# A change to a kernel

A Trainium2 kernel in raw Bass. Each change is traced through the code before it is run; then its result is given, and at the end why.

## The inputs

From the reference program:

~~~python
kernel_name = 'mk_gnn_resnorm_d4_gnn_r64_f66bf6'
~~~

The reference program's inputs, by name, type and shape:

~~~text
x: float32 [100000, 64]
src: int32 [25000]
dst: int32 [25000]
edge_attr_3: float32 [25000, 3]
L0_gnn_Wd1: float32 [3, 64]
L0_gnn_bd1: float32 [64]
L0_gnn_g1: float32 [64]
L0_gnn_b1: float32 [64]
L0_gnn_Wd2: float32 [64, 64]
L0_gnn_bd2: float32 [64]
L0_gnn_g2: float32 [64]
L0_gnn_b2: float32 [64]
L0_gnn_W1: float32 [64, 64]
L0_gnn_W2: float32 [64, 64]
L0_gnn_W3: float32 [64, 64]
L1_gnn_W_l: float32 [64, 64]
L1_gnn_W_r: float32 [64, 64]
L1_gnn_b: float32 [64]
L1_gnn_gamma: float32 [64]
L1_gnn_beta: float32 [64]
L2_gnn_W: float32 [1, 128]
L2_gnn_b: float32 [1]
L3_gnn_W1: float32 [128, 64]
L3_gnn_b1: float32 [128]
L3_gnn_W2: float32 [128, 128]
L3_gnn_b2: float32 [128]
L3_gnn_W3: float32 [64, 128]
L3_gnn_b3: float32 [64]
~~~

## The kernel

This version passes the check below. Parts that the changes do not touch are left out, as marked.

~~~python
import math
import concourse.bass as bass
from concourse import mybir
from contextlib import ExitStack
F32 = mybir.dt.float32
I32 = mybir.dt.int32
BF16 = mybir.dt.bfloat16
F16 = mybir.dt.float16
ALU = mybir.AluOpType
ACT = mybir.ActivationFunctionType
AX = mybir.AxisListType.X
N = 100000
E = 25000
C = 64
H = 128
P = 128
CT = 4
CE = CT * P
ITERS = -(-E // (2 * CE))
EP = ITERS * 2 * CE
NT = EP // P
ST = 10
NODE_ROWS = 8
DN = P * NODE_ROWS
# ... lines 25 to 32 stand in the diff
NODE_PAIRS = D_FULL // 2 + 1
EPS = 1e-5
# ... lines 35 to 40 left out
    def sb(self, name, shape, dt=F32):
        return self.ctx.enter_context(self.nc.sbuf_tensor(name, shape, dt))
    def dram(self, name, shape, dt=F32):
        return self.nc.dram_tensor(name, shape, dt, kind="Internal").ap()
class Stage:
# ... lines 46 to 51 left out
    def sb(self, name, shape, dt=F32):
        return self.ctx.enter_context(self.nc.sbuf_tensor(f"{self.name}_{name}", shape, dt))
    def ps(self, name, shape, dt=F32):
        return self.ctx.enter_context(self.nc.psum_tensor(f"{self.name}_{name}", shape, dt))
    def sem(self, name):
        s = self.nc.alloc_semaphore(f"{self.name}_{name}")
        self.sems.append(s)
        return s
# ... lines 60 to 67 left out
def groups(ap, n):
    return ap.rearrange("p (n f) -> p n f", n=n)
def over(ap, f):
    return ap.unsqueeze(2).to_broadcast([ap.shape[0], ap.shape[1], f])
def row(ap, n):
    return ap.rearrange("(a n) -> a n", a=1)
def build(nc, a, out):
    ctx = ExitStack()
    with ctx:
# ... lines 77 to 80 left out
        k.last = k.sb("last", [P, NT])
# ... lines 82 to 86 left out
        k.dinv = k.sb("dinv", [P, NT])
# ... lines 88 to 134 left out
        update_stage(nc, k)
        with nc.sbuf_tensor("rows", [P, NT * C], F32) as k.rows, nc.sbuf_tensor("dot", [P, NT], F32) as k.dot:
# ... lines 137 to 144 stand in the diff
    v = ap[bass.ds(i, 1)]
    return v.rearrange("a p t f -> (a p) t f")
def index_stage(nc, k, a):
    Q = NT // 2
    with Stage(nc, "ix") as g:
        ends = g.sb("ends", [Q, 6, 2 * P], I32)
        endf = g.sb("endf", [Q, 6, 2 * P])
        told, fore, jump = (g.sb(n, [Q, 2 * P]) for n in ("told", "fore", "jump"))
        marked = g.sem("marked"); wanted_out = g.sem("wanted_out")
        count, cumf, unit, zero_q, root = (g.sb(n, [Q, 2 * P]) for n in ("count", "cumf", "unit", "zero_q", "root"))
        rest = g.sb("rest", [Q, 2 * P])
# ... lines 156 to 162 left out
        dsteps = g.sem("dsteps"); dturned = g.sem("dturned"); dlogs = g.sem("dlogs"); roots_out = g.sem("roots_out")
# ... lines 164 to 170 left out
        dstp = a["dstp"]
# ... lines 172 to 175 left out
                def load(dst, src):
                    sp.dma_start(dst, src).then_inc(loaded, 16)
                    n_loads.append(1)
# ... lines 179 to 368 left out
def reuse(eng, sem, value):
    if not (isinstance(value, int) and value == 0):
        eng.wait_ge(sem, value)
def last_of(j, b):
    return 2 * j + (b + 1)
# ... lines 374 to 707 left out
        self.nc, self.k, self.x, self.first, self.count = nc, k, x, first, count
        F = NODE_ROWS * C
# ... lines 710 to 713 left out
        self.st = [g.sb(f"nst{b}", [P, 3, NODE_ROWS]) for b in range(2)]
# ... lines 715 to 732 left out
    def sp_store(self, sp, i):
        for b in range(2):
            p = self.parts(i, b)
            sp.wait_ge(self.d["norm"], last_of(i, b))
            sp.dma_start(groups(node_rows(self.k.x1, 2 * i + (2 * self.first + b), p), NODE_ROWS // 2), self.twos(b, p))\
                .then_inc(self.x1_out[b], 16)
# ... lines 739 to 744 left out
    def stored(self, sp):
        rest = 1 if self.first + self.count == NODE_PAIRS else 0
        for b in range(2):
            sp.wait_ge(self.x1_out[b], 16 * self.count)
            sp.wait_ge(self.turned_out[b], 16 * (self.count - b * rest))
# ... lines 750 to 821 left out
def attention_stage(nc, k, a):
    with Stage(nc, "at") as g:
        pairs = lambda name, shape, dt=F32: [g.sb(f"{name}{b}", shape, dt) for b in range(2)]
# ... lines 825 to 837 left out
        Q = pairs("Q", [P, 2 * CT * C])
# ... lines 839 to 842 left out
        st = pairs("st", [P, 3, 2 * CT])
# ... lines 844 to 850 left out
        lane = NodeLane(nc, g, k, a["x"], 0, ITERS)
# ... lines 852 to 1147 left out
def ring_count(q, w, per):
    return per // 2 * q + (per // 2 if w else per)
def by_ring(eng, step):
    assert ITERS % 2 == 1
    for q in range(3):
        step(q, q % 2)
    with eng.Fori(0, ITERS // 2 - 1) as j:
        step(2 * j + 3, 1)
        step(2 * j + 4, 0)
# ... lines 1157 to 1163 left out
def again(q):
    return not isinstance(q, int) or q >= 2
# ... lines 1166 to 1177 left out
    def step(q, w, more=True):
# ... lines 1179 to 1199 left out
class DenseLane:
    def __init__(self, nc, g, k, n):
        G, F = NODE_ROWS, NODE_ROWS * C
        self.nc, self.k = nc, k
        sb = lambda name, shape: g.sb(f"{name}{n}", shape)
# ... lines 1205 to 1211 left out
        self.st = sb("st", [P, 8, G])
# ... lines 1213 to 1217 left out
        self.o_out = g.sem(f"o_out{n}")
# ... lines 1219 to 1222 left out
    def sp_load(self, sp, i, w, c):
        if not isinstance(i, int) or i >= 2:
            sp.wait_ge(self.e["mixed2"], i - 1)
        sp.dma_start(self.X[w][:, :], dense_rows(self.k.x1, c)).then_inc(self.x_in[w], 16)
        if not isinstance(c, int) or c < D_FULL:
            sp.dma_start(self.XF[w][:, :], one_block(self.k.x1T, c)).then_inc(self.xf_in[w], 16)
    def sp_store(self, sp, i, c, out):
        sp.wait_ge(self.e["norm4"], i + 1)
        sp.dma_start(dense_rows(out, c), self.O[:, :]).then_inc(self.o_out, 16)
# ... lines 1232 to 1243 left out
    def pe_product(self, pe, i, w, c):
# ... lines 1245 to 1252 left out
    def act_relu(self, act, i):
        e = self.e
        act.wait_ge(e["product"], i + 1)
        reuse(act, e["upright"], i)
        self.nc.scalar.activation(self.U[:, :], self.pY[:, :], ACT.Relu, bias=self.k.col[:, 7:8]).then_inc(e["relu"], 1)
    def act_square(self, act, i):
        e = self.e
        act.wait_ge(e["relu"], i + 1)
        reuse(act, e["sums"], i)
        self.nc.scalar.activation(self.Q[:, :], self.U[:, :], ACT.Square).then_inc(e["sq"], 1)
    def pe_sums(self, pe, i):
# ... lines 1264 to 1269 left out
    def dve_clamp(self, dve, i):
# ... lines 1271 to 1275 left out
    def pe_upright(self, pe, i):
# ... lines 1277 to 1282 left out
    def act_log(self, act, i):
        e, st, s = self.e, self.st, self.nc.scalar
        act.wait_ge(e["clamped"], i + 1)
        reuse(act, e["scaled"], i)
        s.activation(st[:, 1, :], st[:, 0, :], ACT.Ln, scale=2.0 ** 20).then_inc(e["ln"], 1)
    def act_inverse(self, act, i):
        e, st, s = self.e, self.st, self.nc.scalar
        act.wait_ge(e["ln"], i + 1)
        s.activation(st[:, 1, :], st[:, 1, :], ACT.Exp, scale=-0.5, bias=self.k.eps[:, 2:3]).then_inc(e["inv"], 1)
    def dve_scale(self, dve, i):
# ... lines 1293 to 1297 left out
    def dve_mix2(self, dve, i, w):
        e = self.e
        dve.wait_ge(e["scaled"], i + 1)
        reuse(dve, e["sq2"], i)
        self.nc.vector.tensor_tensor(self.Y[:, :], self.T[:, :], self.X[w][:, :], ALU.add).then_inc(e["mixed2"], 1)
    def act_square2(self, act, i):
        e = self.e
        act.wait_ge(e["mixed2"], i + 1)
        reuse(act, e["sumsq2"], i)
        self.nc.scalar.activation(self.R[:, :], self.Y[:, :], ACT.Square).then_inc(e["sq2"], 1)
    def dve_sumsq2(self, dve, i):
# ... lines 1309 to 1313 left out
    def act_log2(self, act, i):
        e, st, s = self.e, self.st, self.nc.scalar
# ... lines 1316 to 1319 left out
    def act_dev2(self, act, i):
        e, st, s = self.e, self.st, self.nc.scalar
        act.wait_ge(e["ln2"], i + 1)
        s.activation(st[:, 3, :], st[:, 3, :], ACT.Exp, scale=-0.5).then_inc(e["dev2"], 1)
    def dve_norm2(self, dve, i, w):
# ... lines 1325 to 1330 left out
    def pe_turn3(self, pe, i, w):
# ... lines 1332 to 1337 left out
    def act_flat3(self, act, i):
        e = self.e
        act.wait_ge(e["turned3"], i + 1)
        reuse(act, e["first"], i)
        self.nc.scalar.activation(self.UF[:, :], self.pH[:, 0, :], ACT.Copy).then_inc(e["flat3"], 1)
    def pe_first(self, pe, i):
# ... lines 1344 to 1348 left out
    def act_hidden(self, act, i):
# ... lines 1350 to 1354 left out
    def pe_second(self, pe, i):
        pe.wait_ge(self.e["hid"], i + 1)
        for h in range(2):
            s = self.nc.tensor.matmul(self.pH[:, h, :], self.k.w2[:, :], self.H1[:, h, :], start=True, stop=True)
        s.then_inc(self.e["second"], 1)
    def act_deeper(self, act, i):
# ... lines 1361 to 1365 left out
    def pe_third(self, pe, i):
# ... lines 1367 to 1372 left out
    def act_zflat(self, act, i):
# ... lines 1374 to 1378 left out
    def pe_zback(self, pe, i):
# ... lines 1380 to 1384 left out
    def dve_max(self, dve, i):
# ... lines 1386 to 1390 left out
    def dve_less(self, dve, i):
# ... lines 1392 to 1396 left out
    def act_exp(self, act, i):
        e = self.e
        act.wait_ge(e["less"], i + 1)
        self.nc.scalar.activation(self.E[:, :], self.E[:, :], ACT.Exp).then_inc(e["exp"], 1)
    def dve_esum(self, dve, i):
        e, v = self.e, self.nc.vector
        dve.wait_ge(e["exp"], i + 1)
        v.tensor_reduce(out=self.st[:, 5, :], in_=groups(self.E[:, :], NODE_ROWS), op=ALU.add, axis=AX)\
            .then_inc(e["esum"], 1)
    def dve_recip(self, dve, i):
        e, v = self.e, self.nc.vector
        dve.wait_ge(e["esum"], i + 1)
        v.reciprocal(self.st[:, 5, :], self.st[:, 5, :]).then_inc(e["erec"], 1)
    def dve_soft(self, dve, i):
        e, G = self.e, NODE_ROWS
        dve.wait_ge(e["erec"], i + 1)
        self.nc.vector.tensor_tensor(groups(self.E[:, :], G), groups(self.E[:, :], G), over(self.st[:, 5, :], C),
                                     ALU.mult).then_inc(e["soft"], 1)
    def dve_mix4(self, dve, i, w):
        e = self.e
        dve.wait_ge(e["soft"], i + 1)
        self.nc.vector.scalar_tensor_tensor(self.E[:, :], self.E[:, :], -1.0 / C, self.X3[w][:, :], ALU.add, ALU.add)\
            .then_inc(e["mixed4"], 1)
    def act_square4(self, act, i):
        e = self.e
        act.wait_ge(e["mixed4"], i + 1)
        reuse(act, e["sumsq4"], i)
        self.nc.scalar.activation(self.Q4[:, :], self.E[:, :], ACT.Square).then_inc(e["sq4"], 1)
    def dve_sumsq4(self, dve, i):
# ... lines 1426 to 1430 left out
    def act_log4(self, act, i):
        e, st, s = self.e, self.st, self.nc.scalar
        act.wait_ge(e["sumsq4"], i + 1)
        reuse(act, e["norm4"], i)
        s.activation(st[:, 7, :], st[:, 6, :], ACT.Ln, scale=1.0 / C, bias=self.k.eps[:, 0:1]).then_inc(e["ln4"], 1)
    def act_dev4(self, act, i):
        e, st, s = self.e, self.st, self.nc.scalar
        act.wait_ge(e["ln4"], i + 1)
        s.activation(st[:, 7, :], st[:, 7, :], ACT.Exp, scale=-0.5).then_inc(e["dev4"], 1)
    def dve_norm4(self, dve, i):
# ... lines 1441 to 1445 left out
class LaneOrder:
    def __init__(self, lane, first, count):
        self.lane, self.first, self.count = lane, first, count
    def of(self, q):
        return tuple(q - d if 0 <= q - d < self.count else None for d in range(3))
    def run(self, eng, step):
        last = self.count - 2 + self.count % 2
# ... lines 1453 to 1459 left out
    def run_queue(self, sp, step):
# ... lines 1461 to 1468 left out
    def load(self, sp, i, w):
        if not isinstance(i, int) or i < self.count:
            self.lane.sp_load(sp, i, w, i + self.first)
    def store(self, sp, i, out):
        if not isinstance(i, int) or 0 <= i < self.count:
# ... lines 1474 to 1479 stand in the diff
        for b in range(2):
            pool.wait_ge(sems["copied"][b], 16 * j)
            gp.tensor_copy(idx[b][:, :], k.pos[:, bass.ds((2 * j + b) * CT, CT)]).then_inc(sems["staged"], 1)
        for b in range(2):
            pool.wait_ge(sems["staged"], last_of(j, b))
            pool.wait_ge(sems["landed"][b], 16 * j + 16)
# ... lines 1486 to 1492 left out
def mean_stage(nc, k, a):
    with Stage(nc, "me") as g:
        pairs = lambda name, shape, dt=F32: [g.sb(f"{name}{b}", shape, dt) for b in range(2)]
        both = lambda name, shape, dt=F32: [pairs(f"{name}{w}", shape, dt) for w in range(2)]
        W = both("W", [P, CT * C])
        X = both("X", [P, CE])
# ... lines 1499 to 1506 left out
        count = NODE_PAIRS - first
        lane = NodeLane(nc, g, k, a["x"], first, count)
# ... lines 1509 to 1522 left out
        def beside(q):
# ... lines 1524 to 1717 left out
def update_stage(nc, k):
    Q2 = NT // 2
    G = 2 * CT
    with Stage(nc, "up") as g:
        pairs = lambda name, shape, dt=F32: [g.sb(f"{name}{b}", shape, dt) for b in range(2)]
        both = lambda name, shape, dt=F32: [pairs(f"{name}{w}", shape, dt) for w in range(2)]
        X = both("X", [P, CE])
# ... lines 1725 to 1727 left out
        Q = pairs("Q", [P, G * C])
# ... lines 1729 to 1733 left out
        st = pairs("st", [P, 5, G])
# ... lines 1735 to 1916 left out
                    v.tensor_tensor(Y[b][:, CT * C:], T[b][:, CT * C:], R[w][b][:, :], ALU.add).then_inc(e["mixed"], 1)
# ... lines 1918 to 1991 left out
def attention2_stage(nc, k):
    Q2 = NT // 2
    G = 2 * CT
    with Stage(nc, "a2") as g:
# ... lines 1996 to 2004 left out
        st = g.sb("st", [P, 2, G])
        more, ahead, behind, cumf, cumb, pre_f, pre_b, zero, lg, mf, mb, top, ex, sf, sb_, al = (
# ... lines 2007 to 2020 left out
        with nc.Block() as block:
            @block.sync
            def _(sp):
                def load(q, w, used=True):
                    if used:
                        sp.wait_ge(e["back"], q - 1)
                    sp.dma_start(groups(D[w][:, :], G), one(by_pair(k.d2), q)).then_inc(own_in[w], 16)
                def store(q, w):
                    sp.wait_ge(e["norm"], q + 1)
                    sp.dma_start(one(by_pair(k.x3), q), groups(X3[w][:, :], G)).then_inc(x3_out[w], 16)
                    sp.wait_ge(e["over"], q + 1)
                    sp.dma_start(one(by_pair(k.d3), q), groups(D3[w][:, :], G)).then_inc(d3_out[w], 16)
# ... lines 2033 to 2090 left out
                def step(q, r, w):
                    if q is not None:
                        turn(q, w)
                        back(q, w)
# ... lines 2095 to 2115 left out
            def _(dve):
# ... lines 2117 to 2199 left out
                def total(q, b):
# ... lines 2201 to 2205 left out
                def step(q, r, w):
# ... lines 2207 to 2215 left out
                    if r is not None:
# ... lines 2217 to 2219 left out
                        v.tensor_tensor(groups(X3[1 - w][:, :], G), groups(pB[1 - w][:, :], G), over(st[:, 1, :], C),
                                        ALU.mult).then_inc(e["norm"], 1)
                    if q is not None:
                        total(q, 1)
                    if r is not None:
                        dve.wait_ge(e["norm"], r + 1)
                        if not isinstance(r, int) or r >= 2:
                            dve.wait_ge(d3_out[1 - w], ring_uses(r, 1 - w, 16) - 16)
                        v.tensor_tensor(groups(D3[1 - w][:, :], G), groups(X3[1 - w][:, :], G),
                                        over(k.dinv[:, bass.ds(r * G, G)], C), ALU.mult).then_inc(e["over"], 1)
                by_step(dve, step)
def gcn1_stage(nc, k, out):
    with Stage(nc, "g1") as g:
        pairs = lambda name, shape, dt=F32: [g.sb(f"{name}{b}", shape, dt) for b in range(2)]
# ... lines 2234 to 2237 left out
        HS = pairs("HS", [P, CT * H])
        HD = pairs("HD", [P, CT * H])
# ... lines 2240 to 2246 stand in the diff
        e = {n: g.sem(n) for n in ("starts", "turned", "flat", "product_s", "summed", "product_d", "relu_s", "done_d")}
        with nc.Block() as block:
# ... lines 2249 to 2254 left out
            def _(sp):
# ... lines 2256 to 2267 left out
                def store(q):
# ... lines 2269 to 2393 left out
            def _(dve):
# ... lines 2395 to 2413 left out
                def step(q, w, x, y, z):
# ... lines 2415 to 2435 left out
                    if x is not None:
                        lane.dve_sumsq2(dve, x)
                    if z is not None:
                        lane.dve_norm4(dve, z)
                    done(q, 1)
# ... lines 2441 to 2447 stand in the diff
        W = both("W", [P, CT * H])
        D = both("D", [P, CT * H])
# ... lines 2450 to 2453 left out
        HS = pairs("HS", [P, CE])
        HD = pairs("HD", [P, CE])
# ... lines 2456 to 2463 stand in the diff
        e = {n: g.sem(n) for n in ("starts", "turned_s", "turned_d", "flat_s", "summed", "joined",
                                   "product_s", "product_d", "relu_s", "relu_d", "third_s", "third_d", "z_s", "z_d")}
        with nc.Block() as block:
# ... lines 2467 to 2472 left out
            def _(sp):
                def own_rows(q, w, used=True):
                    for b in range(2):
# ... lines 2476 to 2481 left out
                        sp.dma_start(rr[w][b][:, :], k.roots[:, bass.ds(i * CE, CE)]).then_inc(own_in[w][b], 16)
                def store(q):
# ... lines 2484 to 2488 left out
                            .then_inc(zd_out[b], 16)
                def step(q, w):
# ... lines 2491 to 2504 stand in the diff
            @block.tensor
            def _(pe):
                t = nc.tensor
                b2 = k.parts[:, H:2 * H]
                def turn_d(q, w, b):
                    pe.wait_ge(own_in[w][b], ring_count(q, w, 32))
# ... lines 2511 to 2514 left out
                def turn_s(q, w, b):
                    pe.wait_ge(got[w][b], ring_count(q, w, 16 * CT))
# ... lines 2517 to 2527 left out
                def third(q, b, h, pt, ready, done):
                    pe.wait_ge(e[ready], last_of(q, b))
                    for n in range(CT):
# ... lines 2531 to 2566 stand in the diff
                s.preload_act_table_set(LN_EXP)
# ... lines 2568 to 2578 left out
                def copy_s(q, b):
# ... lines 2580 to 2624 stand in the diff
                v.memset(S[1][:, :], 0.0).then_inc(e["starts"], 1)
                dve.wait_ge(e["starts"], 1)
                def scan(q, b):
                    at = bass.ds((2 * q + b) * CE, CE)
# ... lines 2629 to 2640 left out
                def scale(q, b):
                    dve.wait_ge(e["third_d"], last_of(q, b))
                    reuse(dve, zd_out[b], 16 * q)
# ... lines 2644 to 2679 stand in the diff
        W = both("W", [P, CE])
        X3 = both("X3", [P, CT * C])
        rr = both("rr", [9, CE], BF16)
        F = both("F", [P, CT * C])
        T = pairs("T", [P, CE])
        O = pairs("O", [P, CT * C])
        Q = pairs("Q", [P, CT * C])
        st = pairs("st", [P, 5, CT])
# ... lines 2688 to 2698 stand in the diff
                                   "esum", "erec", "soft", "mixed", "sq", "sumsq", "ln", "dev", "norm")}
        with nc.Block() as block:
            @block.gpsimd
            def _(pool):
                in_tables, in_out = pool.to_reg(2 * EP - 1), pool.to_reg(N - 1)
                def scatter(q, w):
# ... lines 2705 to 2710 stand in the diff
                            nc.gpsimd.indirect_dma_start(
                                out=out, out_offset=bass.IndirectOffsetOnAxis(ap=ways[w][:, c:c + 1], axis=0),
                                in_=F[w][b][:, t * C:(t + 1) * C], in_offset=None,
                                bounds_check=in_out, oob_is_err=False).then_inc(scattered[w][b], 16)
                        if b == 0 and not (isinstance(q, int) and q == ITERS - 1):
                            if not isinstance(q, int) or q >= 1:
                                for h in range(2):
                                    pool.wait_ge(scattered[1 - w][h], ring_count(q - 1, 1 - w, 16 * CT))
                            stage_columns(nc, ways, 1 - w, k.put, sent, q + 1)
# ... lines 2720 to 2726 stand in the diff
                    scatter(2 * j + 2, 0)
                scatter(ITERS - 2, 1)
                scatter(ITERS - 1, 0)
                for b in range(2):
                    pool.wait_ge(scattered[0][b], 16 * CT * (ITERS // 2 + 1))
                    pool.wait_ge(scattered[1][b], 16 * CT * (ITERS // 2))
            @block.sync
            def _(sp):
# ... lines 2735 to 2746 left out
                def rest(q, w):
                    for b in range(2):
                        if again(q):
                            sp.wait_ge(e["mixed"], 2 * q + (b - 3))
                        sp.dma_start(groups(X3[w][b][:, :], CT), one(by_chunk(k.x3), 2 * q + b))\
                            .then_inc(x3_in[w][b], 16)
                def step(q, w):
                    more = not isinstance(q, int) or q + 2 < ITERS
                    if more:
                        load(q + 2, w)
                    beside.load(sp, q + 2, w)
# ... lines 2758 to 2774 stand in the diff
                pe.wait_ge(e["starts"], 3)
                b3 = k.parts[:, 2 * H:2 * H + C]
                def turn(q, w, b):
                    pe.wait_ge(got[w][b], ring_count(q, w, 16 * CT))
                    pe.wait_ge(own_in[w][b], ring_count(q, w, 32))
# ... lines 2780 to 2784 left out
                def total(q, w, b):
# ... lines 2786 to 2795 left out
                def step(q, w, x, y, z):
# ... lines 2797 to 2808 left out
                    if y is not None:
                        lane.pe_second(pe, y)
                    total(q, w, 0)
                    if y is not None:
                        lane.pe_third(pe, y)
# ... lines 2814 to 2820 stand in the diff
                s.preload_act_table_set(LN_EXP)
# ... lines 2822 to 2825 left out
                def keep(q, b):
                    act.wait_ge(e["totals"], last_of(q, b))
                    s.activation(G3[:, bass.ds((2 * q + b) * (CT * C), CT * C)], pO[b][:, :], ACT.Copy)\
                        .then_inc(e["kept"], 1)
                def step(q, w, x, y, z):
# ... lines 2831 to 2853 left out
                    if z is not None:
                        lane.act_log4(act, z)
                        lane.act_dev4(act, z)
                    if x is not None:
                        lane.act_log2(act, x)
                    keep(q, 0)
# ... lines 2860 to 2881 stand in the diff
                O4 = lambda b: groups(O[b][:, :], CT)
# ... lines 2883 to 2896 left out
                def step(q, w, x, y, z):
# ... lines 2898 to 2912 left out
                    if z is not None:
                        lane.dve_sumsq4(dve, z)
                    if x is not None:
                        lane.dve_sumsq2(dve, x)
                    if z is not None:
# ... lines 2918 to 2962 stand in the diff
        a, b = DenseLane(nc, g, k, 0), DenseLane(nc, g, k, 1)
        W = g.sb("W", [P, G * C])
        V = [g.sb(f"V{h}", [P, CT * C]) for h in range(2)]
# ... lines 2966 to 2973 stand in the diff
            step(2, 1, 0, 0)
            with eng.Fori(0, pairs // 2 - 2) as j:
# ... lines 2976 to 2981 left out
        with nc.Block() as block:
            @block.gpsimd
            def _(pool):
                bound = pool.to_reg(2 * EP - 1)
                def keep(q, h):
                    pool.wait_ge(got[h], 16 * CT * q + 16 * CT)
                    nc.gpsimd.tensor_copy(k.rows[:, bass.ds(q * (G * C) + h * CT * C, CT * C)], V[h][:, :])\
                        .then_inc(kept[h], 1)
# ... lines 2990 to 3016 left out
                keep(ITERS - 1, 1)
# ... lines 3018 to 3030 stand in the diff
                    load(2 * j + 4, 0)
                    store(2 * j)
                    load(2 * j + 5, 1)
                    store(2 * j + 1)
# ... lines 3035 to 3037 left out
                sp.wait_ge(a.o_out, 16 * pairs)
                sp.wait_ge(b.o_out, 16 * pairs)
            @block.tensor
            def _(pe):
                def step(q, r, s, w):
# ... lines 3043 to 3050 stand in the diff
                        b.pe_zback(pe, s)
                        a.pe_zback(pe, s)
# ... lines 3053 to 3223 left out
~~~

## The check

Each version is built for the chip and then run in the instruction-level simulator with its race detector on. The run must end, and the outputs must be finite and agree with the reference within bounds. A version can fail by a data race, a semaphore race, a deadlock, NaN or inf, wrong values, a read of memory that it has not written, or a refusal by the build. The simulator fills memory that was never written with NaN and refuses most reads of bytes that still belong to an earlier tile.

## Change 1, to the kernel above

~~~diff
--- before.py
+++ after.py
@@ -25,8 +25,9 @@
 D_FULL = N // DN
 D_REST = (N - D_FULL * DN) // NODE_ROWS
 D_ITERS = D_FULL // 2
-BLOCKS_G1, BLOCKS_G2, BLOCKS_OU = 23, 22, 23
-BLOCKS_BESIDE = BLOCKS_G1 + BLOCKS_G2 + BLOCKS_OU
+BLOCKS_G1, BLOCKS_OU = 21, 47
+FIRST_OU = D_FULL - BLOCKS_OU
+FIRST_G1 = FIRST_OU - BLOCKS_G1
 NONE = 1 << 20
 BEFORE = P + 1
 QUARTER = -(-2 * ITERS // 4)
@@ -137,8 +138,8 @@
             dense_stage(nc, k, out)
             attention2_stage(nc, k)
         gcn1_stage(nc, k, out)
-        gcn2_stage(nc, k, out)
-        output_stage(nc, k, out)
+        gcn2_stage(nc, k)
+        output_stage(nc, k, a, out)
 def by_chunk(ap):
     return ap.rearrange("(i t p) f -> i p t f", t=CT, p=P)
 def one(ap, i):
@@ -1474,6 +1475,37 @@
             self.lane.sp_store(sp, i, i + self.first, out)
     def stored(self, eng):
         eng.wait_ge(self.lane.o_out, 16 * self.count)
+class LateOrder(LaneOrder):
+    def run_late(self, eng, step, late):
+        last = 2 * ITERS
+        assert ITERS % 2 == 1 and self.count % 2 == 1 and ITERS + 4 < self.count < last - 1
+        for q in range(3):
+            step(q, q % 2, *self.of(q))
+        with eng.Fori(0, (ITERS - 3) // 2) as j:
+            step(2 * j + 3, 1, 2 * j + 3, 2 * j + 2, 2 * j + 1)
+            step(2 * j + 4, 0, 2 * j + 4, 2 * j + 3, 2 * j + 2)
+        for q in range(ITERS, ITERS + 2):
+            late(q - ITERS, q % 2, *self.of(q))
+        with eng.Fori(0, (self.count - ITERS - 2) // 2) as j:
+            late(2 * j + 2, 1, 2 * j + (ITERS + 2), 2 * j + (ITERS + 1), 2 * j + ITERS)
+            late(2 * j + 3, 0, 2 * j + (ITERS + 3), 2 * j + (ITERS + 2), 2 * j + (ITERS + 1))
+        for q in range(self.count, last):
+            late(q - ITERS, q % 2, *self.of(q))
+    def queue_late(self, sp, step, late):
+        for q in range(2):
+            step(q, q)
+        with sp.Fori(0, (ITERS - 5) // 2) as j:
+            step(2 * j + 2, 0)
+            step(2 * j + 3, 1)
+        for q in range(ITERS - 3, ITERS):
+            step(q, q % 2)
+        for q in range(ITERS, ITERS + 2):
+            late(q, q % 2, q - ITERS)
+        with sp.Fori(0, (self.count - ITERS - 4) // 2) as j:
+            late(2 * j + (ITERS + 2), 1, 2 * j + 2)
+            late(2 * j + (ITERS + 3), 0, 2 * j + 3)
+        for q in range(self.count - 2, 2 * ITERS):
+            late(q, q % 2, q - ITERS)
 def override_rows(nc, pool, k, table, width, idx, landing, sems, trips, bound):
     gp = nc.gpsimd
     with pool.Fori(0, trips) as j:
@@ -2240,7 +2272,7 @@
         pA = [g.ps(f"pA{b}", [P, CE]) for b in range(2)]
         pB = [g.ps(f"pB{b}", [P, CT * H]) for b in range(2)]
         lane = DenseLane(nc, g, k, 7)
-        beside = LaneOrder(lane, 0, BLOCKS_G1)
+        beside = LaneOrder(lane, FIRST_G1, BLOCKS_G1)
         got, own_in = ([g.pair(f"{n}{w}_") for w in range(2)] for n in ("got", "own_in"))
         hs_out = g.pair("hs_out"); hd_out = g.pair("hd_out")
         cols = pairs("cols", [P, 2 * CT], I32); staged = g.sem("staged"); passed = g.sem("passed")
@@ -2441,7 +2473,7 @@
                     if x is not None:
                         lane.dve_norm2(dve, x, w)
                 beside.run(dve, step)
-def gcn2_stage(nc, k, out):
+def gcn2_stage(nc, k):
     with Stage(nc, "g2") as g:
         pairs = lambda name, shape, dt=F32: [g.sb(f"{name}{b}", shape, dt) for b in range(2)]
         both = lambda name, shape, dt=F32: [pairs(f"{name}{w}", shape, dt) for w in range(2)]
@@ -2456,8 +2488,6 @@
         Z = pairs("Z", [P, 2 * CT * C])
         pS = [g.ps(f"pS{b}", [P, CE]) for b in range(2)]
         pD = [g.ps(f"pD{b}", [P, CE]) for b in range(2)]
-        lane = DenseLane(nc, g, k, 7)
-        beside = LaneOrder(lane, BLOCKS_G1, BLOCKS_G2)
         got, own_in = ([g.pair(f"{n}{w}_") for w in range(2)] for n in ("got", "own_in"))
         zs_out = g.pair("zs_out"); zd_out = g.pair("zd_out")
         cols = pairs("cols", [P, 2 * CT], I32); staged = g.sem("staged"); passed = g.sem("passed")
@@ -2491,14 +2521,14 @@
                     more = not isinstance(q, int) or q + 2 < ITERS
                     if more:
                         own_rows(q + 2, w)
-                    beside.load(sp, q + 2, w)
                     store(q)
-                    beside.store(sp, q - 2, out)
                 for q in range(2):
                     own_rows(q, q, used=False)
-                    beside.load(sp, q, q)
-                beside.run_queue(sp, step)
-                beside.stored(sp)
+                with sp.Fori(0, ITERS // 2 - 1) as j:
+                    step(2 * j, 0)
+                    step(2 * j + 1, 1)
+                for q in range(ITERS - 3, ITERS):
+                    step(q, q % 2)
                 for b in range(2):
                     sp.wait_ge(zs_out[b], 16 * ITERS)
                     sp.wait_ge(zd_out[b], 16 * ITERS)
@@ -2531,36 +2561,20 @@
                         i = t.matmul(pt[b][:, n * C:n * C + C], h[b][:, n * P:n * P + P], k.w3[:, :],
                                      start=True, stop=True)
                     i.then_inc(e[done], 1)
-                def step(q, w, x, y, z):
-                    if x is not None:
-                        lane.pe_product(pe, x, w, None)
+                def step(q, w):
                     turn_s(q, w, 0)
                     turn_s(q, w, 1)
-                    if y is not None:
-                        lane.pe_turn3(pe, y, 1 - w)
                     turn_d(q, w, 0)
                     turn_d(q, w, 1)
                     second_s(q, 0)
-                    if y is not None:
-                        lane.pe_first(pe, y)
                     second_s(q, 1)
-                    if x is not None:
-                        lane.pe_sums(pe, x)
                     second_d(q, w, 0)
-                    if y is not None:
-                        lane.pe_second(pe, y)
-                    if x is not None:
-                        lane.pe_upright(pe, x)
                     third(q, 0, HS, pS, "relu_s", "third_s")
                     third(q, 1, HS, pS, "relu_s", "third_s")
                     second_d(q, w, 1)
-                    if y is not None:
-                        lane.pe_third(pe, y)
                     third(q, 0, HD, pD, "relu_d", "third_d")
                     third(q, 1, HD, pD, "relu_d", "third_d")
-                    if y is not None:
-                        lane.pe_zback(pe, y)
-                beside.run(pe, step)
+                by_ring(pe, step)
             @block.scalar
             def _(act):
                 s = nc.scalar
@@ -2580,45 +2594,16 @@
                     act.wait_ge(e["third_s"], last_of(q, b))
                     reuse(act, zs_out[b], 16 * q)
                     s.activation(Z[b][:, CT * C:], pS[b][:, 0:CT * C], ACT.Copy).then_inc(e["z_s"], 1)
-                def step(q, w, x, y, z):
-                    if x is not None:
-                        lane.act_relu(act, x)
+                def step(q, w):
                     flat(q, 0)
                     flat(q, 1)
-                    if y is not None:
-                        lane.act_flat3(act, y)
-                    if x is not None:
-                        lane.act_square(act, x)
-                    if y is not None:
-                        lane.act_hidden(act, y)
-                    if x is not None:
-                        lane.act_log(act, x)
                     relu_s(q, 0)
-                    if z is not None:
-                        lane.act_exp(act, z)
                     relu_s(q, 1)
-                    if x is not None:
-                        lane.act_inverse(act, x)
                     relu_d(q, 0)
-                    if y is not None:
-                        lane.act_deeper(act, y)
                     relu_d(q, 1)
-                    if z is not None:
-                        lane.act_square4(act, z)
-                    if x is not None:
-                        lane.act_square2(act, x)
-                    if y is not None:
-                        lane.act_zflat(act, y)
-                    if x is not None:
-                        lane.act_log2(act, x)
                     copy_s(q, 0)
                     copy_s(q, 1)
-                    if x is not None:
-                        lane.act_dev2(act, x)
-                    if z is not None:
-                        lane.act_log4(act, z)
-                        lane.act_dev4(act, z)
-                beside.run(act, step)
+                by_ring(act, step)
             @block.vector
             def _(dve):
                 v = nc.vector
@@ -2644,36 +2629,15 @@
                     v.tensor_tensor(groups(Z[b][:, 0:CT * C], CT), groups(pD[b][:, 0:CT * C], CT),
                                     over(k.dinv2[:, bass.ds((2 * q + b) * CT, CT)], C), ALU.mult)\
                         .then_inc(e["z_d"], 1)
-                def step(q, w, x, y, z):
+                def step(q, w):
                     scan(q, 0)
-                    if z is not None:
-                        lane.dve_max(dve, z)
                     join(q, 0)
                     scan(q, 1)
-                    if z is not None:
-                        lane.dve_less(dve, z)
                     join(q, 1)
-                    if x is not None:
-                        lane.dve_clamp(dve, x)
-                        lane.dve_scale(dve, x)
-                    if z is not None:
-                        lane.dve_esum(dve, z)
-                        lane.dve_recip(dve, z)
-                        lane.dve_soft(dve, z)
-                        lane.dve_mix4(dve, z, w)
-                    if x is not None:
-                        lane.dve_mix2(dve, x, w)
-                        lane.dve_sumsq2(dve, x)
-                    if z is not None:
-                        lane.dve_sumsq4(dve, z)
                     scale(q, 0)
                     scale(q, 1)
-                    if x is not None:
-                        lane.dve_norm2(dve, x, w)
-                    if z is not None:
-                        lane.dve_norm4(dve, z)
-                beside.run(dve, step)
-def output_stage(nc, k, out):
+                by_ring(dve, step)
+def output_stage(nc, k, a, out):
     with Stage(nc, "ou") as g:
         pairs = lambda name, shape, dt=F32: [g.sb(f"{name}{b}", shape, dt) for b in range(2)]
         both = lambda name, shape, dt=F32: [pairs(f"{name}{w}", shape, dt) for w in range(2)]
@@ -2688,11 +2652,15 @@
         twice = g.sb("twice", [P, C])
         G3 = g.sb("G3", [P, NT * C])
         cols = pairs("cols", [P, 2 * CT], I32); ways = pairs("ways", [P, 2 * CT], I32)
+        ends_of = g.sb("ends_of", [1, ITERS], I32)
+        share = g.sb("share", [1, ITERS])
+        needed = g.sb("needed", [1, ITERS], I32)
+        ends_in = g.sem("ends_in"); told = g.sem("told"); copied = g.sem("copied")
         staged = g.sem("staged"); sent = g.sem("sent"); passed = g.sem("passed")
         pA = [g.ps(f"pA{b}", [P, CE]) for b in range(2)]
         pO = [g.ps(f"pO{b}", [P, CT * C]) for b in range(2)]
         lane = DenseLane(nc, g, k, 7)
-        beside = LaneOrder(lane, BLOCKS_G1 + BLOCKS_G2, BLOCKS_OU)
+        beside = LateOrder(lane, FIRST_OU, BLOCKS_OU)
         got, own_in, x3_in, scattered = ([g.pair(f"{n}{w}_") for w in range(2)]
                                          for n in ("got", "own_in", "x3_in", "scattered"))
         e = {n: g.sem(n) for n in ("starts", "turned", "flat", "summed", "totals", "kept", "max", "less", "scaled", "exp",
@@ -2705,6 +2673,14 @@
                     pool.wait_ge(sent, q + 1)
                     for b in range(2):
                         pool.wait_ge(e["norm"], last_of(q, b))
+                        if again(q):
+                            pool.wait_ge(scattered[w][b], ring_count(q, w, 16 * CT) - 16 * CT)
+                        nc.gpsimd.tensor_copy(F[w][b][:, :], G3[:, bass.ds((2 * q + b) * (CT * C), CT * C)])\
+                            .then_inc(copied, 1)
+                    blocks = nc.gpsimd.value_load(needed[0:1, bass.ds(q, 1)], min_val=16, max_val=16 * BLOCKS_OU)
+                    pool.wait_ge(lane.o_out, blocks)
+                    for b in range(2):
+                        pool.wait_ge(copied, last_of(q, b))
                         pool.sem_inc(passed, 1)
                         for t in range(CT):
                             c = b * CT + t
@@ -2720,7 +2696,7 @@
                 gather_loop(nc, pool, k, cols, staged, passed, k.t5, lambda w, b, t: ends(W[w][b])[:, t, 0, :],
                             e["turned"], got, in_tables)
                 stage_columns(nc, ways, 0, k.put, sent, 0)
-                beside.stored(pool)
+                pool.wait_ge(told, 3)
                 scatter(0, 0)
                 with pool.Fori(0, ITERS // 2 - 1) as j:
                     scatter(2 * j + 1, 1)
@@ -2758,17 +2734,21 @@
                     if more:
                         row_in(q + 2, w)
                     beside.store(sp, q - 2, out)
+                def late(q, w, f):
+                    beside.load(sp, q + 2, w)
+                    if not isinstance(f, int) or f + 2 < ITERS:
+                        rest(f + 2, 1 - w)
+                    beside.store(sp, q - 2, out)
+                sp.dma_start(ends_of[:, :], a["dstp"][BEFORE:BEFORE + EP].rearrange("(a q e) -> a q e", a=1, q=ITERS)
+                             [:, :, 2 * CE - 1], allow_slow_non_contiguous=True).then_inc(ends_in, 16)
+                rest(0, 0)
+                rest(1, 1)
                 for q in range(2):
                     load(q, q, used=False)
                     row_in(q, q, used=False)
                     beside.load(sp, q, q)
-                beside.run_queue(sp, step)
-                rest(0, 0)
-                rest(1, 1)
-                with sp.Fori(0, ITERS // 2 - 1) as j:
-                    rest(2 * j + 2, 0)
-                    rest(2 * j + 3, 1)
-                rest(ITERS - 1, 0)
+                beside.queue_late(sp, step, late)
+                beside.stored(sp)
             @block.tensor
             def _(pe):
                 t = nc.tensor
@@ -2814,7 +2794,22 @@
                     total(q, w, 1)
                     if y is not None:
                         lane.pe_zback(pe, y)
-                beside.run(pe, step)
+                def late(f, w, x, y, z):
+                    if x is not None:
+                        lane.pe_product(pe, x, w, None)
+                    if y is not None:
+                        lane.pe_turn3(pe, y, 1 - w)
+                    if x is not None:
+                        lane.pe_sums(pe, x)
+                    if y is not None:
+                        lane.pe_first(pe, y)
+                    if x is not None:
+                        lane.pe_upright(pe, x)
+                    if y is not None:
+                        lane.pe_second(pe, y)
+                        lane.pe_third(pe, y)
+                        lane.pe_zback(pe, y)
+                beside.run_late(pe, step, late)
             @block.scalar
             def _(act):
                 s = nc.scalar
@@ -2860,22 +2855,53 @@
                     if x is not None:
                         lane.act_dev2(act, x)
                     keep(q, 1)
-                def finish(q, w):
-                    for b in range(2):
-                        act.wait_ge(e["scaled"], last_of(q, b))
+                def soft(f):
+                    for b in range(2):
+                        act.wait_ge(e["scaled"], last_of(f, b))
                         s.activation(O[b][:, :], O[b][:, :], ACT.Exp).then_inc(e["exp"], 1)
-                    for b in range(2):
-                        act.wait_ge(e["mixed"], last_of(q, b))
+                def squares(f):
+                    for b in range(2):
+                        act.wait_ge(e["mixed"], last_of(f, b))
                         s.activation(Q[b][:, :], O[b][:, :], ACT.Square).then_inc(e["sq"], 1)
-                    for b in range(2):
-                        act.wait_ge(e["sumsq"], last_of(q, b))
+                def spread(f):
+                    for b in range(2):
+                        act.wait_ge(e["sumsq"], last_of(f, b))
                         s.activation(st[b][:, 3, :], st[b][:, 3, :], ACT.Ln, scale=1.0 / C, bias=k.eps[:, 0:1])\
                             .then_inc(e["ln"], 1)
                     for b in range(2):
-                        act.wait_ge(e["ln"], last_of(q, b))
+                        act.wait_ge(e["ln"], last_of(f, b))
                         s.activation(st[b][:, 4, :], st[b][:, 3, :], ACT.Exp, scale=-0.5).then_inc(e["dev"], 1)
-                beside.run(act, step)
-                by_two(act, finish)
+                def late(f, w, x, y, z):
+                    if x is not None:
+                        lane.act_relu(act, x)
+                        lane.act_square(act, x)
+                    if y is not None:
+                        lane.act_flat3(act, y)
+                    if z is not None:
+                        lane.act_exp(act, z)
+                    soft(f)
+                    if y is not None:
+                        lane.act_hidden(act, y)
+                    if x is not None:
+                        lane.act_log(act, x)
+                        lane.act_inverse(act, x)
+                    if z is not None:
+                        lane.act_square4(act, z)
+                    if y is not None:
+                        lane.act_deeper(act, y)
+                    if x is not None:
+                        lane.act_square2(act, x)
+                    squares(f)
+                    if y is not None:
+                        lane.act_zflat(act, y)
+                    if z is not None:
+                        lane.act_log4(act, z)
+                        lane.act_dev4(act, z)
+                    if x is not None:
+                        lane.act_log2(act, x)
+                        lane.act_dev2(act, x)
+                    spread(f)
+                beside.run_late(act, step, late)
             @block.vector
             def _(dve):
                 v = nc.vector
@@ -2918,45 +2944,81 @@
                         lane.dve_norm4(dve, z)
                     if x is not None:
                         lane.dve_norm2(dve, x, w)
-                def finish(q, w):
-                    part = lambda b: groups(G3[:, bass.ds((2 * q + b) * (CT * C), CT * C)], CT)
-                    for b in range(2):
-                        dve.wait_ge(e["kept"], last_of(q, b))
-                        v.tensor_reduce(out=st[b][:, 0, :], in_=part(b), op=ALU.max, axis=AX).then_inc(e["max"], 1)
-                    for b in range(2):
-                        dve.wait_ge(e["max"], last_of(q, b))
-                        reuse(dve, e["norm"], 2 * q)
-                        v.tensor_tensor(O4(b), part(b), over(st[b][:, 0, :], C), ALU.subtract).then_inc(e["less"], 1)
-                    for b in range(2):
-                        dve.wait_ge(e["less"], last_of(q, b))
-                        v.tensor_tensor(O4(b), O4(b), over(k.dinv[:, bass.ds((2 * q + b) * CT, CT)], C),
+                part = lambda f, b: groups(G3[:, bass.ds((2 * f + b) * (CT * C), CT * C)], CT)
+                def top(f):
+                    for b in range(2):
+                        dve.wait_ge(e["kept"], last_of(f, b))
+                        v.tensor_reduce(out=st[b][:, 0, :], in_=part(f, b), op=ALU.max, axis=AX).then_inc(e["max"], 1)
+                    for b in range(2):
+                        dve.wait_ge(e["max"], last_of(f, b))
+                        reuse(dve, e["norm"], 2 * f)
+                        v.tensor_tensor(O4(b), part(f, b), over(st[b][:, 0, :], C), ALU.subtract).then_inc(e["less"], 1)
+                def by_degree(f):
+                    for b in range(2):
+                        dve.wait_ge(e["less"], last_of(f, b))
+                        v.tensor_tensor(O4(b), O4(b), over(k.dinv[:, bass.ds((2 * f + b) * CT, CT)], C),
                                         ALU.mult).then_inc(e["scaled"], 1)
-                    for b in range(2):
-                        dve.wait_ge(e["exp"], last_of(q, b))
+                def total(f):
+                    for b in range(2):
+                        dve.wait_ge(e["exp"], last_of(f, b))
                         v.tensor_reduce(out=st[b][:, 1, :], in_=O4(b), op=ALU.add, axis=AX).then_inc(e["esum"], 1)
                     for b in range(2):
-                        dve.wait_ge(e["esum"], last_of(q, b))
+                        dve.wait_ge(e["esum"], last_of(f, b))
                         v.reciprocal(st[b][:, 2, :], st[b][:, 1, :]).then_inc(e["erec"], 1)
-                    for b in range(2):
-                        dve.wait_ge(e["erec"], last_of(q, b))
+                def mix(f, w):
+                    for b in range(2):
+                        dve.wait_ge(e["erec"], last_of(f, b))
                         v.tensor_tensor(O4(b), O4(b), over(st[b][:, 2, :], C), ALU.mult).then_inc(e["soft"], 1)
                     for b in range(2):
-                        dve.wait_ge(e["soft"], last_of(q, b))
-                        dve.wait_ge(x3_in[w][b], ring_count(q, w, 16))
+                        dve.wait_ge(e["soft"], last_of(f, b))
+                        dve.wait_ge(x3_in[w][b], ring_count(f, w, 16))
                         v.scalar_tensor_tensor(O[b][:, :], O[b][:, :], -1.0 / C, X3[w][b][:, :], ALU.add, ALU.add)\
                             .then_inc(e["mixed"], 1)
-                    for b in range(2):
-                        dve.wait_ge(e["sq"], last_of(q, b))
+                def sumsq(f):
+                    for b in range(2):
+                        dve.wait_ge(e["sq"], last_of(f, b))
                         v.tensor_reduce(out=st[b][:, 3, :], in_=groups(Q[b][:, :], CT), op=ALU.add, axis=AX)\
                             .then_inc(e["sumsq"], 1)
-                    for b in range(2):
-                        dve.wait_ge(e["dev"], last_of(q, b))
-                        if again(q):
-                            dve.wait_ge(scattered[w][b], ring_count(q, w, 16 * CT) - 16 * CT)
-                        v.tensor_tensor(groups(F[w][b][:, :], CT), O4(b), over(st[b][:, 4, :], C), ALU.mult)\
-                            .then_inc(e["norm"], 1)
-                beside.run(dve, step)
-                by_two(dve, finish)
+                def norm(f):
+                    for b in range(2):
+                        dve.wait_ge(e["dev"], last_of(f, b))
+                        v.tensor_tensor(part(f, b), O4(b), over(st[b][:, 4, :], C), ALU.mult).then_inc(e["norm"], 1)
+                def late(f, w, x, y, z):
+                    if z is not None:
+                        lane.dve_max(dve, z)
+                        lane.dve_less(dve, z)
+                    top(f)
+                    if x is not None:
+                        lane.dve_clamp(dve, x)
+                    by_degree(f)
+                    if z is not None:
+                        lane.dve_esum(dve, z)
+                        lane.dve_recip(dve, z)
+                        lane.dve_soft(dve, z)
+                        lane.dve_mix4(dve, z, w)
+                    total(f)
+                    if x is not None:
+                        lane.dve_scale(dve, x)
+                        lane.dve_mix2(dve, x, w)
+                    mix(f, 1 - w)
+                    if z is not None:
+                        lane.dve_sumsq4(dve, z)
+                    if x is not None:
+                        lane.dve_sumsq2(dve, x)
+                    if z is not None:
+                        lane.dve_norm4(dve, z)
+                    sumsq(f)
+                    if x is not None:
+                        lane.dve_norm2(dve, x, w)
+                    norm(f)
+                dve.wait_ge(ends_in, 16)
+                v.tensor_scalar(share[:, :], ends_of[:, :], 16.0 / DN, 16.0 - 16.0 * FIRST_OU, ALU.mult, ALU.add)\
+                    .then_inc(told, 1)
+                dve.wait_ge(told, 1)
+                v.tensor_scalar(share[:, :], share[:, :], 16.0, 16.0 * BLOCKS_OU, ALU.max, ALU.min).then_inc(told, 1)
+                dve.wait_ge(told, 2)
+                v.tensor_copy(needed[:, :], share[:, :]).then_inc(told, 1)
+                beside.run_late(dve, step, late)
 def dense_stage(nc, k, out):
     G = NODE_ROWS
     with Stage(nc, "de") as g:
@@ -2966,8 +3028,10 @@
         cols = [g.sb(f"cols{w}", [P, G], I32) for w in range(2)]
         got, kept = g.pair("got"), g.pair("kept")
         staged = g.sem("staged"); passed = g.sem("passed"); weighed = g.sem("weighed"); dotted = g.sem("dotted")
-        pairs = (D_FULL + 1 - BLOCKS_BESIDE) // 2
-        assert (D_FULL + 1 - BLOCKS_BESIDE) % 2 == 0 and pairs % 2 == 1
+        pairs = (FIRST_G1 + 1) // 2
+        assert (FIRST_G1 + 1) % 2 == 0 and pairs % 2 == 1
+        def second(i):
+            return D_FULL if isinstance(i, int) and i == pairs - 1 else 2 * i + 1
         def run(eng, step):
             step(0, None, None, 0)
             step(1, 0, None, 1)
@@ -3018,13 +3082,11 @@
             @block.sync
             def _(sp):
                 def load(i, w):
-                    a.sp_load(sp, i, w, 2 * i + BLOCKS_BESIDE)
-                    b.sp_load(sp, i, w, 2 * i + (BLOCKS_BESIDE + 1))
+                    a.sp_load(sp, i, w, 2 * i)
+                    b.sp_load(sp, i, w, second(i))
                 def store(i):
-                    a.sp_store(sp, i, 2 * i + BLOCKS_BESIDE, out)
-                    if isinstance(i, int) and i == pairs - 1:
-                        sp.wait_ge(a.o_out, 16 * pairs)
-                    b.sp_store(sp, i, 2 * i + (BLOCKS_BESIDE + 1), out)
+                    a.sp_store(sp, i, 2 * i, out)
+                    b.sp_store(sp, i, second(i), out)
                 for i in range(4):
                     load(i, i % 2)
                 with sp.Fori(0, pairs // 2 - 2) as j:
@@ -3043,8 +3105,8 @@
                     if q is not None:
                         if isinstance(q, int) and q == pairs - 1:
                             b.pe_turn(pe, q, w)
-                        b.pe_product(pe, q, w, 2 * q + (BLOCKS_BESIDE + 1))
-                        a.pe_product(pe, q, w, 2 * q + BLOCKS_BESIDE)
+                        b.pe_product(pe, q, w, second(q))
+                        a.pe_product(pe, q, w, 2 * q)
                     if r is not None:
                         b.pe_turn3(pe, r, 1 - w)
                     if s is not None:
~~~

### Trace

**Step 1. The hunks, in order.**
- Constants: `BLOCKS_G1, BLOCKS_OU = 21, 47`, with `FIRST_OU` and `FIRST_G1` added. `BLOCKS_BESIDE` goes.
- `build`: `gcn2_stage` loses `out`, `output_stage` gains `a`.
- `LateOrder`: two new loop drivers.
- `gcn1_stage`: lane starts at `FIRST_G1`.
- `gcn2_stage`: lane removed, `by_ring` on PE, ACT and DVE, a plain loop on SP.
- `output_stage`: `ends_of`, `share`, `needed`, semaphores `ends_in`, `told`, `copied`. Pool copies G3 to F and waits on `o_out` by a register. SP gets `late`, the finish work is split into pieces and interleaved with the lane, and `norm` writes into G3.
- `dense_stage`: blocks 0 upward, `second(i)`, and the ordering wait on `a.o_out` removed.

**Step 2. Block cover.** N=100000 and DN=1024 give D_FULL=97; ITERS=25, EP=25600, NT=200. FIRST_OU=97-47=50 and FIRST_G1=29. Dense pairs = 30/2 = 15, odd, so both asserts hold. Lane a takes 0,2,..,28; lane b takes 1,..,27 and, at i=14, block 97. G1 takes 29..49 and OU takes 50..96. Each of 0..97 appears once. `second` needs a Python int at the last trip. The load loop covers `2 * j + 5` with j up to 4, which is 13, so 14 lies outside it; on PE the existing `isinstance(q, int) and q == pairs - 1` depends on the same thing.

**Step 3. Removed wait in dense.** Block 97 stores all 128 partitions of O, while only D_REST=84 partitions' worth of rows remain, so it presumably overlaps block 96 (`dense_rows` is not shown). The old wait kept 96 before 97. Now a ends at block 28, disjoint from 97. Block 96 is written two stages later, after `sp.wait_ge(b.o_out, 16 * pairs)` ends the dense queue. Both compute the same rows. x1T of block 96 exists: `stored` leaves out only the turn for b=1 of the last pair, block 97.

**Step 4. gcn1 with 21 blocks.** `last` = 21-2+1 = 20, the value the old count 22 gave in gcn2. The loop bodies are left out; x=20 is still below 21, so nothing printed conflicts.

**Step 5. gcn2.** SP: j 0..10 gives q 0..21, own rows 2..23; then 22 loads 24, and 23 and 24 load nothing. Stores cover 0..24. `by_ring` runs 0,1,2 then 3..24 with matching parity. Every deleted wait on `beside` goes with its lane; the z/own chains are untouched.

**Step 6. `run_late`.** Assert: 29 < 47 < 49. Steps 0..2, then j 0..10 gives 3..24. late: q=25,26 (f=0,1), then ten trips x=27..46, f=2..21, then q=47,48,49 with f=22,23,24; `of(47)`=(None,46,45), `of(48)`=(None,None,46), `of(49)` all None. Every x, y and z of 0..46 occurs once, and w=q%2 throughout.

**Step 7. `queue_late`.** Steps 0,1, then 2..21, then 22..24; the `load` of q=22 is 24 and of 23 is skipped. `beside.load` reaches 26. late 25 and 26 load 27 and 28; nine trips q=27..44 load 29..46; 45 onward is refused by `i < self.count`. Stores q-2 run 0..46 and stop at q=48. `rest(f + 2, 1 - w)`: f=0, w=1 gives rest(2,0); f=22 gives rest(24,0); f=23 is skipped. DVE calls `mix(f, 1 - w)`, the same slot. The wait for rest(2), b=0, is mixed>=1, which is trip 0's own mix, so X3 is free.

**Step 8. Can the interleaved late bodies lock?**
- DVE `clamp(x)` stands before `by_degree(f)`. It needs PE `pe_sums`, which needs ACT `act_square`, placed second on ACT before `soft(f)`. Open.
- DVE `esum(z)` needs `act_exp(z)`, which needs less(z), earlier on DVE, and on ACT follows flat3(y), which needs turned3(y), from the previous trip's norm2.
- DVE `total(f)` needs `soft(f)`, which needs `by_degree(f)`: earlier on DVE.
- DVE `scale(x)` needs inverse(x), after hidden(y); that needs PE first(y), after flat3(y). Open.
- ACT `square4(z)` needs mix4(z), earlier on DVE. ACT `square2(x)` needs mix2(x), after scale. ACT `squares(f)` needs mix(f). None needs later ACT work.
- DVE norm4(z) needs dev4(z), behind zflat(y): PE third, deeper, second, hidden, all issued earlier. norm2(x) needs dev2, ahead of `spread(f)`. norm(f) needs spread(f), which needs sumsq(f), issued before norm2.
- SP late(q) waits mixed2 of q, mixed of f, and norm4 of q-2, in DVE's own order.

No cycle appears.

**Step 9. Reuse of O, Q, st, G3.** O is rewritten after `reuse(dve, e["norm"], 2 * f)`. Q at f+1 follows ACT's own wait on sumsq(f). st column 4 at f+1 is written after mixed(f+1), which follows norm(f). G3 part f is read by max and subtract, both completed before dev(f); norm then writes it. ACT's keep of that part is ordered by `dve.wait_ge(e["kept"], last_of(f, b))`.

**Step 10. Pool copy.** It waits norm>=2q+1+b and, for q=2, w=0, scattered>=64+64-64=64, the four DMAs of q=0. GpSimd reads SBUF only, so the no-PSUM rule is met. Scatter reads F after `pool.wait_ge(copied, last_of(q, b))`, the completion wait that the Trainium skill's GPSIMD page asks for instead of program order.

**Step 11. `needed`.** End index of step q is 1024q+1023, matching `2 * CE - 1` per group of 1024; the slice gives [1,25], the same as `ends_of`. share = 16·end/1024 + 16 - 800. For end in block m this is 16(m-49)+16r, 0<=r<1, while blocks 50..m need 16(m-49). Truncation and rounding both stay enough. The clamps 16 and 752 equal the `value_load` bounds; even a pad of 1<<20 clamps to 752. Pool waits told>=3 before the first read, and DVE has a wait between each pair of told writes.

**Step 12. A value such as 16k+5.** The Trainium skill's DMA page says intermediate counts say nothing about that DMA, and that two in flight may fill each other's counts. Only the first 16k matter here. Since O is a single buffer, norm4 of the next block should wait for the last store; that body is left out. If so, exceeding 16k implies k complete stores.

**Step 13. Scatter beside later stores to `out`.** Is this a DRAM race? Scatter q reaches rows up to its step's last dst if dst is sorted, as the segment scans imply, and remaining stores hit higher blocks. The q=24 step, reaching the pads, clamps to 752 if pads are large. Rows are disjoint by actual index. A detector that took the whole `out` as the footprint would object; nothing printed settles that. The order of `dstp` is also not shown.

**Step 14. Space and names.** About 300 bytes are added; `ends_of` avoids Pool's `ends`. DVE's new `total` and `norm` could shadow unseen helpers of `step`; those lines are left out.

**Step 15. Weighing.** No printed line yields a fault. The riskiest access is the scatter into `out` while lane stores go on, closed by `pool.wait_ge(lane.o_out, blocks)`. The residual risk is a race report there. The forecast is a pass.

Verdict before the run: it passes the check (chance of passing: 75 in 100).

### Result

The version failed with a semaphore race.

~~~text
SemaphoreRace: Pool (I-15274) waits for semaphore $110 ou_o_out7 >= 750, which can be met part-way through SP (I-15666) (incremented it to 752): on hardware the wait may pass before all of it has landed.
~~~

## Trying a fix

Pool waits for `ou_o_out7 >= 750`, while an SP store raises that semaphore to 752. Each lane store adds 16, so 752 is the 47th store complete; 736 is the 46th. A count of 750 can be reached while the 47th store is still landing. The change sets this off with `16.0 / DN`: `share` becomes 16·end/1024 − 784, whose fraction of a block survives as a remainder of 16, and `needed` passes it to `pool.wait_ge(lane.o_out, blocks)`. An end of 98176 gives exactly 750. Step 12 considered such a value and let it through. The repair must supply whole blocks times 16. Converting to an integer in blocks and scaling afterwards, on DVE, leaves Pool's load and its bounds as they are. No other printed wait takes a loaded value.

~~~diff
--- before.py
+++ after.py
@@ -2697,5 +2697,5 @@
                             e["turned"], got, in_tables)
                 stage_columns(nc, ways, 0, k.put, sent, 0)
-                pool.wait_ge(told, 3)
+                pool.wait_ge(told, 5)
                 scatter(0, 0)
                 with pool.Fori(0, ITERS // 2 - 1) as j:
@@ -3013,9 +3013,13 @@
                     norm(f)
                 dve.wait_ge(ends_in, 16)
-                v.tensor_scalar(share[:, :], ends_of[:, :], 16.0 / DN, 16.0 - 16.0 * FIRST_OU, ALU.mult, ALU.add)\
+                v.tensor_scalar(share[:, :], ends_of[:, :], 1.0 / DN, 1.0 - 1.0 * FIRST_OU, ALU.mult, ALU.add)\
                     .then_inc(told, 1)
                 dve.wait_ge(told, 1)
-                v.tensor_scalar(share[:, :], share[:, :], 16.0, 16.0 * BLOCKS_OU, ALU.max, ALU.min).then_inc(told, 1)
+                v.tensor_scalar(share[:, :], share[:, :], 1.0, 1.0 * BLOCKS_OU, ALU.max, ALU.min).then_inc(told, 1)
                 dve.wait_ge(told, 2)
+                v.tensor_copy(needed[:, :], share[:, :]).then_inc(told, 1)
+                dve.wait_ge(told, 3)
+                v.tensor_scalar(share[:, :], needed[:, :], 16.0, 0.0, ALU.mult, ALU.add).then_inc(told, 1)
+                dve.wait_ge(told, 4)
                 v.tensor_copy(needed[:, :], share[:, :]).then_inc(told, 1)
                 beside.run_late(dve, step, late)
~~~

Every loaded count is now a multiple of 16 from 16 to 752. Truncation gives the block of the step's last row, rounding at most one more, and SP waits for no scatter, so the larger count cannot lock. Pool waits for all five `told` increments. The risk left is the scatter into `out` beside later stores, which the semaphore fault may have hidden, and the likely wait in the left-out `dve_norm4` that keeps one store in flight. A pass is the likelier end. Chance of passing: 77 in 100.

The patched version passed the check.

The run confirms that targets in whole multiples of 16 satisfy the check; the patched version was not run on a chip. It does not show whether the conversion truncates or rounds. If it rounds, Pool may wait for one block more than the rows need and so gives up a little of the overlap; the rest of the change stays. The wait in `dve_norm4` was a guess at left-out lines. No printed line shows another place to mend.

## Why change 1 failed

A wait must not be satisfiable part-way through a DMA's increment; the check reports that as a semaphore race. The Trainium skill's DMA page agrees that an intermediate value does not tell which bytes landed. Before the change, `beside.stored(pool)` waited for `16 * self.count`, a whole count, ahead of every scatter.

Block 95 needs only 46 stores. With the single `O`, the next store likely follows the previous one's landing, so likely only the checker objects and a chip would scatter correctly (not run). On that reading, which rests on the left-out body of `dve_norm4`, the patch only quiets the check: the stores that a scatter needs had already landed at 750.

The trace in hindsight. Step 12 went wrong. It cited the rule on intermediate counts, then set it aside with "Only the first 16k matter here". That argues about landed data, which probably holds, but assumes that the race detector accepts it, while the check lists a semaphore race separately. Step 11 already had the formula with the term 16r; setting it beside `.then_inc(self.o_out, 16)` shows targets off a multiple of 16 for almost any sorted `dstp`, with the clamps repairing only the ends of the range. Step 15, "No printed line yields a fault", falls with it. Step 3 also miscounts: `output_stage` follows `dense_stage` after attention2, gcn1 and gcn2, so block 96 is written four stages later, not two; its conclusion stands. The race report that step 13 feared did not come: the patched version, which still scatters into `out` beside the lane's stores, passed.

To carry over. To carry over, as a rule: when a change computes a wait value at run time for a semaphore raised only by DMAs, 16 at a time, check that every value it can take is a whole multiple of 16; enough landed data does not excuse a wait that can be met part-way through a DMA's increment.
